# A change to a kernel

A Trainium2 kernel in raw Bass. Each change is traced through the code before it is run; then its result is given, and at the end why.

## The inputs

From the reference program:

~~~python
kernel_name = 'mk_recurrent_d2_jaxref_r8_f7e1cc'
~~~

The reference program's inputs, by name, type and shape:

~~~text
L0_attn_x: float32 [4, 256, 256]
L0_attn_Wq: float32 [256, 256]
L0_attn_Wk: float32 [256, 256]
L0_attn_Wv: float32 [256, 256]
L0_attn_Wo: float32 [256, 256]
L0_ffn_router_weight: float32 [16, 256]
L0_ffn_router_bias: float32 [16]
L0_ffn_gate_up_proj: float32 [16, 256, 512]
L0_ffn_gate_up_proj_bias: float32 [16, 512]
L0_ffn_down_proj: float32 [16, 256, 256]
L0_ffn_down_proj_bias: float32 [16, 256]
L1_attn_Wqk: float32 [256, 256]
L1_attn_bqk: float32 [256]
L1_attn_Wv: float32 [256, 256]
L1_attn_bv: float32 [256]
L1_attn_Wu: float32 [256, 256]
L1_attn_bu: float32 [256]
L1_attn_Wo: float32 [256, 256]
L1_attn_bo: float32 [256]
L1_attn_ln_g: float32 [256]
L1_attn_ln_b: float32 [256]
L1_ffn_router_w: float32 [256, 32]
L1_ffn_w_gate: float32 [32, 256, 96]
L1_ffn_w_up: float32 [32, 256, 96]
L1_ffn_w_down: float32 [32, 96, 256]
L1_ffn_ws_gate: float32 [256, 512]
L1_ffn_ws_up: float32 [256, 512]
L1_ffn_ws_down: float32 [512, 256]
~~~

## The kernel

This version passes the check below. Parts that the changes do not touch are left out, as marked.

~~~python
import concourse.bass as bass
from concourse import mybir
from contextlib import ExitStack
P = 128
D = 256
KD = D // P
TOK = 1024
NTT = TOK // P
TOPK = 4
HEADS, DH = 16, 16
BATCH, SEQ = 4, 256
HALF = 8
# ... lines 13 to 20 left out
NT0, NT1 = tiles_needed(E0), tiles_needed(E1)
# ... lines 22 to 38 left out
        for w, scale in ((0, -np.float32(DH) ** -0.5), (1, 1.0)):
# ... lines 40 to 44 left out
def build_program(nc, x, consts, wqkv0, wo0, wr0, rb0, gub0, dnb0, gu0, dn0,
                  wqvu1, b768, wo1, lnrow, bo1, wr1, gu1, dn1, wsgu, wsdn, out):
    f32, bf16, fp16, i32, u32 = mybir.dt.float32, mybir.dt.bfloat16, mybir.dt.float16, mybir.dt.int32, mybir.dt.uint32
    ALU, ACT, AX = mybir.AluOpType, mybir.ActivationFunctionType, mybir.AxisListType
    ctx = ExitStack()
    with ctx:
        def sb(name, shape, dt=f32):
            return ctx.enter_context(nc.sbuf_tensor(name, shape, dt))
        def sem(name):
            return ctx.enter_context(nc.semaphore(name))
        xn_dram = [nc.dram_tensor(f"xn_rows{n}", (TOK, D), f32, kind="Internal").ap() for n in (0, 1)]
        ys_dram = [nc.dram_tensor(f"sorted_rows{n}", (nt * P, D), f32, kind="Internal").ap()
# ... lines 57 to 69 left out
        big = sb("experts", [P, E0 * KD * 2 * F0 + E0 * KD * D])
# ... lines 71 to 92 left out
        til = sb("til", [P, 5120])
# ... lines 94 to 104 left out
        xg = til[:, 0:1024].rearrange("p (s n) -> p s n", s=4)
        xgT = til[:, 1024:1536].rearrange("p (s k t) -> p s k t", s=2, k=KD)
        gbuf = til[:, 1536:2048].rearrange("p (s n) -> p s n", s=2)
        ubuf = til[:, 2048:2560].rearrange("p (s n) -> p s n", s=2)
        sig = til[:, 2560:3072].rearrange("p (s n) -> p s n", s=2)
        hbuf = til[:, 3072:3584].rearrange("p (s n) -> p s n", s=2)
        hT = til[:, 3584:4096].rearrange("p (s k t) -> p s k t", s=2, k=KD)
        ybuf = til[:, 4096:5120].rearrange("p (s n) -> p s n", s=4)
        pr = [til[:, 384 * n:384 * (n + 1)] for n in range(6)]
# ... lines 114 to 120 stand in the diff
        shs = til[:, 2048:3072].rearrange("p (s t) -> p s t", s=2)
        a1T = til[:, 3072:3584].rearrange("p (s k t) -> p s k t", s=2, k=KD)
        fbuf = til[:, 3584:4096].rearrange("p (s n) -> p s n", s=2)
        fsig = til[:, 512:1024].rearrange("p (s n) -> p s n", s=2)
        rou = sb("rou", [P, 3584])
        oh = rou[:, 0:512].bitcast(bf16)
        sl4 = rou[:, 512:1536]
# ... lines 128 to 141 stand in the diff
        mv = sb("mv", [P, NTT, 2])
        sd = sb("sd", [P, NTT])
        rstd = sb("rstd", [P, NTT])
        lgt = sb("lgt", [P, NTT * E1])
        top = sb("top", [P, NTT, 8])
        topi = sb("topi", [P, NTT, 8], u32)
        topf = sb("topf", [P, NTT, TOPK])
        wraw = sb("wraw", [P, NTT, TOPK])
        wsum = sb("wsum", [P, NTT])
        wtop = sb("wtop", [P, NTT, TOPK])
# ... lines 152 to 155 left out
        slotf = sb("slotf", [P, NTT * TOPK])
        slotu = [sb(f"slotu{n}", [P, NTT * TOPK], u32) for n in (0, 1)]
        tile0 = sb("tile_base", [P, NTT * TOPK])
        gidx = sb("gidx", [P, NT1], u32)
        texcol = sb("texcol", [P, 1])
# ... lines 161 to 167 stand in the diff
        ps = ctx.enter_context(nc.psum_tensor("ps", [P, 8, 512], f32))
        psf = ps[:, :, :].rearrange("p b n -> p (b n)")
        s_x = [sem(f"x_in{h}") for h in range(2)]
        s_cst, s_wr, s_bias, s_wqkv, s_wo0, s_gu0, s_dn0, s_w1, s_wqvu1, s_small1, s_tab1 = map(sem, (
# ... lines 172 to 179 left out
        class Layer:
            def __init__(self, n):
# ... lines 182 to 195 left out
                self.wide_read = sem(f"wide_read{n}")
                self.wexp_out = sem(f"top_exps{n}")
                self.m_ready = sem(f"choices{n}")
                self.rank_done = sem(f"ranks_done{n}")
# ... lines 200 to 206 stand in the diff
                self.gu_done = sem(f"gate_up_done{n}")
                if n == 0:
                    self.g_ready = sem("gate_ready")
# ... lines 210 to 212 left out
                self.h_ready = sem(f"hidden_ready{n}")
                self.hT_done = sem(f"hidden_turned{n}")
                self.hT_ready = sem(f"hT_ready{n}")
# ... lines 216 to 241 stand in the diff
            "shared_up_done", "shared_sig", "shared_ready", "shared_down_done"))
        def ge(eng, s, v):
            if v > 0:
                eng.wait_ge(s, v)
        def run_steps(total, body, stages):
            for u in range(min(lag for lag, _, _ in stages), total + max(lag for lag, _, _ in stages)):
                for lag, every, work in stages:
                    v = u - lag
                    if v % every == 0 and 0 <= v < total:
                        work(v // every, v // every % (body // every))
        def run_tiles(s, stages, rows=()):
            body = 8 if s.n else 4
            def slot4(work):
                return lambda t, j: work(t, t % 4)
            tile_stages = [(lag, every, slot4(work)) for lag, every, work in stages]
            run_steps(s.NT, body, tile_stages + (list(rows) if s.n else []))
        def run_pairs(stages):
            run_steps(BATCH * HEADS // 2, BATCH * HEADS // 2, stages)
# ... lines 260 to 263 left out
        def _(sp):
            x_rows = x.rearrange("(t p) d -> p t d", p=P)
            for h, t in enumerate((slice(0, 4), slice(4, 8))):
                sp.dma_start(xr[:, t, :], x_rows[:, t, :]).then_inc(s_x[h], 16)
            sp.dma_start(cst[:, :], consts).then_inc(s_cst, 16)
            sp.dma_start(wqkv_sb[:, :, 3 * D:3 * D + E0], wr0).then_inc(s_wqkv, 16)
            sp.dma_start(wqkv_sb[:, :, 0:3 * D], wqkv0).then_inc(s_wqkv, 16)
            sp.dma_start(rb0_sb[:, :], rb0.partition_broadcast(P)).then_inc(s_wr, 16)
            sp.wait_ge(s_pool, 1)
            for j in range(3):
                sp.dma_start(bias_f[32 * j:32 * j + E0, 0:2 * F0], gub0).then_inc(s_bias, 16)
                sp.dma_start(bias_f[32 * j:32 * j + E0, 2 * F0:], dnb0).then_inc(s_bias, 16)
            for c in range(4):
                e = slice(c * 4, c * 4 + 4)
                sp.dma_start(gu0_sb.rearrange("p (e n) -> p e n", e=E0)[:, e, :], gu0[:, e, :]).then_inc(s_gu0, 16)
            for c in range(4):
                e = slice(c * 4, c * 4 + 4)
                sp.dma_start(dn0_sb.rearrange("p (e n) -> p e n", e=E0)[:, e, :], dn0[:, e, :]).then_inc(s_dn0, 16)
            def store_xn(s):
                for i in range(NTT):
                    sp.wait_ge(s.xn_ready, i + 1)
                    sp.dma_start(xn_dram[s.n][i * P:(i + 1) * P, :], xn[:, i, :]).then_inc(s.xn_stored, 16)
            def store_tiles(s):
                rows = ys_dram[s.n].rearrange("(t p) d -> t p d", p=P)
                def store(t, j):
                    sp.wait_ge(s.y_ready, t + 1)
                    sp.dma_start(rows[t], ybuf[:, j, :]).then_inc(s.y_stored[j], 16)
                for t in range(s.NT):
                    store(t, t % 4)
            sp.wait_ge(L[0].gu_done, 1)
            sp.dma_start(wo0_sb[:, :, :], wo0).then_inc(s_wo0, 16)
            sp.dma_start(b768_sb[:, :], b768.partition_broadcast(P)).then_inc(s_small1, 16)
            sp.dma_start(lnb_sb[:, :], lnrow[1:2, :].partition_broadcast(P)).then_inc(s_small1, 16)
            sp.wait_ge(L[0].wide_done, NTT)
            sp.dma_start(wqkv_sb[:, :, 0:3 * D], wqvu1).then_inc(s_wqvu1, 16)
            sp.dma_start(wqkv_sb[:, :, 3 * D:], wr1).then_inc(s_wqvu1, 16)
# ... lines 300 to 306 stand in the diff
            sp.dma_start(wsgu_sb, wsgu).then_inc(s_tab1, 16)
            sp.dma_start(wsdn_sb, wsdn).then_inc(s_tab1, 16)
            sp.dma_start(wo1_sb, wo1).then_inc(s_tab1, 16)
            sp.dma_start(lng_sb, lnrow[0:1, :].partition_broadcast(P)).then_inc(s_tab1, 16)
            sp.dma_start(bo1_sb, bo1.partition_broadcast(P)).then_inc(s_tab1, 16)
            store_xn(L[1])
            store_tiles(L[1])
            for i in range(NTT):
                sp.wait_ge(L[1].g_done, i + 1)
                sp.dma_start(out[i * P:(i + 1) * P, :], xr[:, i, :]).then_inc(s_out, 16)
            sp.wait_ge(s_out, 16 * NTT)
        @block.gpsimd
        def _(po):
            chain = [0]
            def link(ins):
                chain[0] += 1
                ins.then_inc(s_pool, 1)
                po.wait_ge(s_pool, chain[0])
            def gather_tiles(s):
                ge(po, s.xn_stored, 16 * NTT)
                po.wait_ge(s.lists, 1)
                def gather(t):
                    if t >= 4:
                        po.wait_ge(s.xgT_done, t - 3)
                    po.indirect_dma_start(xg[:, t % 4, :], None, xn_dram[s.n],
                                          bass.IndirectOffsetOnAxis(ap=gidx[:, t:t + 1], axis=0))\
                      .then_inc(s.xg_full[t % 4], 16)
# ... lines 334 to 339 stand in the diff
                for t in range(4, s.NT):
                    gather(t)
                    if s.n == 0 and t % 4 == 3 and t // 4 <= NTT:
                        rotate(t // 4 - 1, (t // 4 - 1) % 2, t // 4 - 1)
            def rotate(i, tt, n):
                ct, st = (cst[:, c + 2 * DH * tt:c + 2 * DH * (tt + 1)].rearrange("p (w d) -> p w d", w=2) for c in (C_COS, C_SIN))
                raw = qk_raw[:, bass.ds(i, 1), :].rearrange("p o (w h d) -> p (o w) h d", w=2, d=DH)
                half = DH // 2
                def wide(a, lo, hi):
                    return a[:, :, lo:hi].unsqueeze(2).broadcast_to([P, 2, HEADS, hi - lo])
                po.tensor_tensor(rtmp[:, :, :, 0:half], raw[:, :, :, half:DH], wide(st, 0, half), ALU.mult).then_inc(s_rst, 1)
                po.tensor_tensor(rtmp[:, :, :, half:DH], raw[:, :, :, 0:half], wide(st, half, DH), ALU.mult).then_inc(s_rst, 1)
                po.wait_ge(s_rst, n * 3 + 2)
                po.tensor_tensor(raw, raw, wide(ct, 0, DH), ALU.mult).then_inc(s_rst, 1)
# ... lines 354 to 366 stand in the diff
            link(po.memset(bias_f[:, :], 0.0))
            po.wait_ge(s_bias, 96)
            po.wait_ge(L[0].xn_ready, NTT)
            for j in range(3):
                rows = slice(32 * j, 32 * j + 32)
                if j < 2:
                    link(po.tensor_copy(bias_p[:, :], bias_f[:, :]))
                    link(po.tensor_copy(bias_bf[rows, :], bias_p[rows, :]))
                    link(po.tensor_tensor(bias_f[:, :], bias_f[:, :], bias_p[:, :], ALU.subtract))
                else:
                    po.tensor_copy(bias_bf[rows, :], bias_f[rows, :]).then_inc(s_bsp, 1)
                    po.wait_ge(s_bsp, 1)
            po.wait_ge(s_cst, 16)
# ... lines 380 to 406 stand in the diff
            ac.activation(rstd[:, 0:1], ones_e[:, 0:1], ACT.Sqrt)
            def turned(s, i):
                ac.wait_ge(s.xT_done, i + 1)
                ac.activation(s.xnT[:, :, i * P:(i + 1) * P],
                              ps[:, i % 2, 0:D].rearrange("p (k t) -> p k t", k=KD), ACT.Copy).then_inc(s.xnT_ready, 1)
            def narrow(s, i):
                ac.wait_ge(s.lg_read, i + 1)
                to = v_rows[:, i, :] if s.n == 0 else u1r[:, i, :]
                ac.activation(to, ps[:, 4 + i % 4, 0:D], ACT.Copy).then_inc(s.nar_read, 1)
            def wide(s, i):
                ac.wait_ge(s.wide_done, i + 1)
                if s.n == 0:
                    ac.activation(qk_raw[:, i, :], ps[:, 4 + i % 4, :], ACT.Copy).then_inc(s.wide_read, 1)
                else:
                    ac.activation(rows1[:, 0:2, i, :], ps[:, 4 + i % 4, :].rearrange("p (w n) -> p w n", w=2), ACT.Copy)\
                      .then_inc(s.wide_read, 1)
            def turn_and_project(s):
# ... lines 424 to 432 left out
                for i in range(NTT):
                    ac.wait_ge(s.eq_ready, i + 1)
                    ac.activation(bmat[:, i, :, 0:s.NT], eqt[:, i, :, 0:s.NT], ACT.Copy, scale=tokid[:, i:i + 1]).then_inc(s.b_ready, 1)
# ... lines 436 to 439 left out
            def top_exp(s):
                ac.wait_ge(s.lists, 3)
                ac.activation(wraw[:, :, :], wraw[:, :, :], ACT.Exp).then_inc(s.wexp_out, 1)
            def tiles(s):
                def turn(t, j):
# ... lines 445 to 449 left out
                def gate(t, j):
                    if s.n == 0:
                        ac.wait_ge(s.g_ready, t + 1)
                        ac.activation(sig[:, j % 2, 0:s.F], gbuf[:, j % 2, :], ACT.Sigmoid, scale=ALPHA)\
# ... lines 454 to 458 left out
                        ac.activation(sig[:, j % 2, 0:s.F], ps[:, 2 + j % 2, 0:s.F], ACT.Sigmoid)\
                          .then_inc(s.sig_ready, 1)
                def weigh(t, j):
# ... lines 462 to 468 stand in the diff
                    if i >= 1:
                        ac.wait_ge(s_rowm, i)
                    ac.activation(rowsig, rows1[:, 1:3, bass.ds(i, 1), :].rearrange("p w o n -> p (w o) n"), ACT.Sigmoid)\
# ... lines 472 to 474 left out
                run_tiles(s, [(0, 1, turn), (4, 1, weigh), (1, 1, gate)], [(3, 8, row_sigmoid)])
# ... lines 476 to 481 left out
            def stack(n, j):
                ac.wait_ge(s_stkT, n + 1)
                ac.activation(stk[:, n % 2, :, :], ps[:, 7, :].rearrange("p (w t) -> p w t", w=2), ACT.Copy).then_inc(s_stk, 1)
            def probs(half):
                def work(p, j):
                    h = 2 * p + half
                    ac.wait_ge(s_mx, h * 2 + 2)
                    for tt, cols in ((0, slice(0, P)), (1, slice(P, 3 * P))):
                        ins = ac.activation(pr[h % len(pr)][:, cols], pr[h % len(pr)][:, cols], ACT.Exp,
                                            bias=mxs[:, h % len(pr), tt:tt + 1], scale=-1.0)
                    ins.then_inc(s_exp, 1)
                return work
            def values(half):
                def work(b, j):
                    if b > 0:
                        ac.wait_ge(s_pv, 4 * b + 2 * half - 2)
                    ac.activation(vst[:, half, :, :, 0:DH], v_rows[:, bass.ds(b * 2, 2), HALF * DH * half:HALF * DH * (half + 1)]
                                  .rearrange("p t (h d) -> p t h d", d=DH), ACT.Copy).then_inc(s_vst, 1)
                return work
            def probs_turned_act(p, j):
                ac.wait_ge(s_pT, 2 * p + 2)
                if p >= 4:
                    ac.wait_ge(s_pv, p // 2 - 1)
                ac.activation(prT[2 * p % 8 + 1], ps[:, 5, 0:3 * P], ACT.Copy).then_inc(s_pTa, 1)
            def attended(n, j):
                ac.wait_ge(s_pv, n + 1)
                if n >= 2:
                    ac.wait_ge(s_oa, n // 2)
                ac.activation(otb[:, n % 2 * SEQ:(n % 2 + 1) * SEQ], ps[:, 6, n % 2 * SEQ:(n % 2 + 1) * SEQ], ACT.Copy).then_inc(s_otr, 1)
            def turned0(n, j):
# ... lines 512 to 519 stand in the diff
            ac.activation(sd[:, :], sd[:, :], ACT.Sqrt).then_inc(L[1].sd_ready, 1)
            turn_and_project(L[1])
            top_exp(L[1])
            tiles(L[1])
            ac.wait_ge(s_z, 3 * NTT)
            for b in range(BATCH):
                ac.activation(qexp[:, 2 * b:2 * b + 2, :], q1r[:, 2 * b:2 * b + 2, :], ACT.Exp).then_inc(s_qe, 1)
# ... lines 527 to 551 left out
            for i in range(NTT):
# ... lines 553 to 558 left out
                if i >= 2:
                    ac.wait_ge(s_gate1, i - 1)
                ac.activation(fsig[:, i % 2, :], f1r[:, i, :], ACT.Sigmoid).then_inc(L[1].fsig_ready, 1)
        @block.tensor
        def _(pe):
            now = [pe.alloc_register(f"expert_now{j}") for j in range(4)]
            before = [pe.alloc_register(f"expert_before{j}") for j in range(4)]
            def turn(s, i):
# ... lines 567 to 582 left out
            def wide(s, i):
                if i < 4:
                    pe.wait_ge(s.nar_read, i + 5)
                else:
                    pe.wait_ge(s.wide_read, i - 3)
# ... lines 588 to 591 left out
            def count(s, p):
# ... lines 593 to 597 left out
                if p == 0:
                    pe.matmul(ranks[:, 0, :], tri_bf[:, :], cnt[:, 0, :], start=True, stop=True)
                for j in (2 * p, 2 * p + 1):
                    pe.matmul(ranks[:, j + 1:, :], ones_bf[:, :], cnt[:, j, :].unsqueeze(1).broadcast_to([P, NTT - j, s.E]),
# ... lines 602 to 607 stand in the diff
            def place(s, i):
                pe.wait_ge(s.ab_ready, i + 1)
                pe.wait_ge(s.b_ready, i + 1)
                for k in range(TOPK):
                    mm = pe.matmul(ps[:, 2, 0:s.NT], amat[:, i, k, :], bmat[:, i, k, 0:s.NT],
                                   start=(i == 0 and k == 0), stop=(i == NTT - 1 and k == TOPK - 1))
                if i == NTT - 1:
                    mm.then_inc(s.rank_done, 1)
            def route(s):
                pe.wait_ge(s_cst, 16)
                for i in range(NTT + 1):
                    if i < NTT:
                        turn(s, i)
# ... lines 621 to 636 left out
            def tiles(s):
                pe.wait_ge(s.lists, 2)
# ... lines 639 to 642 left out
                def experts(g, j):
# ... lines 644 to 647 left out
                def turn(t, j):
# ... lines 649 to 654 left out
                def up(t, j):
# ... lines 656 to 666 left out
                    for k in range(KD):
                        mm = pe.matmul(ps[:, b0, 0:w], xgT[:, j % 2, k, :], gu[:, bass.ds(e * (KD * w) + k * w, w)],
                                       start=(s.n == 1 and k == 0), stop=(k == KD - 1))
                    mm.then_inc(s.gu_done, 1)
                def turn_h(t, j):
                    if t == 0:
                        pe.wait_ge(s.wide_read, NTT)
# ... lines 674 to 677 left out
                        mm = pe.transpose(ps[0:s.FP, 4 + j % 2, k * P:(k + 1) * P], hbuf[:, j % 2, k * s.FP:(k + 1) * s.FP], ident)
                    mm.then_inc(s.hT_done, 1)
                def down(t, j):
# ... lines 681 to 686 stand in the diff
                        pe.matmul(ps[:, 6 + j % 2, 0:D], selc[:, t:t + 1].broadcast_to([96, P]), dnb_bf,
                                  start=True, stop=False)
                    pe.wait_ge(s.hT_ready, t + 1)
                    for k in range(s.KF):
                        mm = pe.matmul(ps[:, 6 + j % 2, 0:D], hT[0:s.FP, j % 2, k, :],
# ... lines 692 to 698 stand in the diff
            pe.wait_ge(s_rope, NTT)
            def turn_stack(n, j):
                if n == 0:
# ... lines 702 to 704 left out
                if n >= 5 and n % 2 == 1:
                    pe.wait_ge(s_oTr, (n - 3) // 2)
                if n >= 8 and n % 4 == 0:
                    pe.wait_ge(s_s, n // 4 - 1)
# ... lines 709 to 734 left out
            def attend(n, j):
# ... lines 736 to 749 left out
                mm.then_inc(s_pv, 1)
            def turn_back(m, j):
                pe.wait_ge(s_otr, 2 * m + 2)
                pe.wait_ge(s_stk, min(2 * m + 5, 4 * BATCH))
                if m >= 1:
                    pe.wait_ge(s_oTr, m)
                if m >= 2 and m % 2 == 0:
                    pe.wait_ge(s_s, m // 2)
# ... lines 758 to 762 left out
            def turn_rows(m, j):
# ... lines 764 to 766 left out
                mm.then_inc(s_oT, 1)
            def project0(tt):
                def work(b, j):
                    if tt == 0:
                        pe.wait_ge(s_oTr, b * 2 + 2)
                        pe.wait_ge(s_stk, min(4 * b + 8, 4 * BATCH))
                    for k in range(KD):
                        mm = pe.matmul(ps[:, 7, tt * D:(tt + 1) * D], oTs[:, k, tt * P:(tt + 1) * P], wo0_sb[:, k, :],
                                       start=(k == 0), stop=(k == KD - 1))
                    if tt == 1:
                        mm.then_inc(s_wo, 1)
# ... lines 778 to 780 left out
            pe.wait_ge(s_s, BATCH)
# ... lines 782 to 801 left out
            def keys_values(b):
                if b == 0:
                    pe.wait_ge(L[1].y_ready, NT1)
# ... lines 805 to 837 left out
            for i in range(NTT + 1):
                if i < NTT:
                    shared_down(i)
                    pe.wait_ge(s_a1n, i + 1)
# ... lines 842 to 857 left out
        def _(ve):
            chain = [0]
            def link(ins):
                chain[0] += 1
                ins.then_inc(s_dve, 1)
                ve.wait_ge(s_dve, chain[0])
            def variances(s, h):
                ve.wait_ge(s_x[h], 16)
                for i in range(4 * h, 4 * h + 4):
                    ins = ve.bn_stats(bnst[:, i, :], xr[:, i, :])
                link(ins)
                for i in range(4 * h, 4 * h + 4):
                    ins = ve.bn_aggr(mv[:, i, :], bnst[:, i, :])
                link(ins)
                ve.tensor_scalar(sd[:, 4 * h:4 * h + 4], mv[:, 4 * h:4 * h + 4, 1], EPS, None, ALU.add).then_inc(s.ve_ready, 1)
# ... lines 873 to 878 left out
            def choices(s, p):
                E = s.E
# ... lines 881 to 884 left out
                for i in (2 * p, 2 * p + 1):
                    ve.wait_ge(s.nar_done, i + 1)
                    out_l = ps[:, 4 + i % 4, D:D + E]
                    if s.n == 0:
                        ve.tensor_tensor(lg[:, i, :], out_l, rb0_sb[:, :], ALU.add).then_inc(s.lg_read, 1)
# ... lines 890 to 892 left out
                for i in (2 * p, 2 * p + 1):
                    ins = ve.max(top[:, i, :], lg[:, i, :])
                link(ins)
                for i in (2 * p, 2 * p + 1):
                    ins = ve.max_index(topi[:, i, :], top[:, i, :], lg[:, i, :])
# ... lines 898 to 903 left out
                with nc.allow_low_precision("zeros and ones: a token's four experts differ"):
                    ve.tensor_reduce(mcnt[:, 0:NTT * E].rearrange("p (t e) -> p t e", e=E)[:, two, :],
                                     ohp.rearrange("p t k e -> p t e k"), AX.X, ALU.add).then_inc(s.m_ready, 1)
            def route(s):
                E, NT = s.E, s.NT
# ... lines 909 to 912 left out
                big = 1.5 * 2 ** 30
                for p in range(NTT // 2):
                    choices(s, p)
                ve.wait_ge(s.rank_done, 1)
# ... lines 917 to 928 left out
                for i in range(NTT):
                    pick = slice(i * TOPK, (i + 1) * TOPK)
                    ve.tensor_tensor(eqt[:, i, :, 0:NT], iota_t[:, 0:NT].unsqueeze(1).broadcast_to([P, TOPK, NT]),
                                     tile0[:, pick].unsqueeze(2).broadcast_to([P, TOPK, NT]), ALU.is_equal).then_inc(s.eq_ready, 1)
                    ve.tensor_tensor(amat[:, i, :, :], iota_m[:, :].unsqueeze(1).broadcast_to([P, TOPK, P]),
                                     slotf[:, pick].unsqueeze(2).broadcast_to([P, TOPK, P]), ALU.is_equal).then_inc(s.ab_ready, 1)
                link(ve.tensor_scalar(nts[:, 0:E], enda[:, 0:E], 1.0 / P, tokid[:, 0:1], ALU.mult, ALU.is_le))
                link(ve.tensor_reduce(texcol[:, :], nts[:, 0:E], AX.X, ALU.add))
                ve.tensor_scalar(texcol[:, :], texcol[:, :], float(E - 1), None, ALU.min).then_inc(s.ab_ready, 1)
                ve.wait_ge(s.rank_done, 2)
                ve.tensor_copy(gidx[:, 0:NT], ps[:, 2, 0:NT]).then_inc(s.lists, 1)
                ve.wait_ge(s.rank_done, 3)
                ins = ve.tensor_copy(texi[:, :], ps[:, 3, 384:384 + P])
                if s.n == 0:
                    ins = ve.tensor_scalar(selc[:, :], ps[0:96, 3, 384:384 + NT], pmod[0:96, :], None, ALU.is_equal)
                ins.then_inc(s.lists, 1)
                ve.scalar_tensor_tensor(out=slotu[s.n][:, :], in0=slotf[:, :], scalar=63.5, in1=tile0[:, :], op0=ALU.add, op1=ALU.add)
                ve.tensor_tensor(wraw[:, :, :], top[:, :, 0:TOPK], top[:, :, 0:1].broadcast_to([P, NTT, TOPK]), ALU.subtract)\
                  .then_inc(s.lists, 1)
                ve.wait_ge(s.wexp_out, 1)
                link(ve.tensor_reduce(wsum[:, :], wraw[:, :, :], AX.X, ALU.add))
# ... lines 950 to 955 stand in the diff
                    ve.wait_ge(s.gu_done, t + 1)
                    g, u = ps[:, 2 + j % 2, 0:F], ps[:, 2 + j % 2, F:2 * F]
                    if s.n == 0:
# ... lines 959 to 961 left out
                        ve.scalar_tensor_tensor(out=ubuf[:, j % 2, :], in0=ubuf[:, j % 2, :], scalar=1.0, in1=gbuf[:, j % 2, :],
                                                op0=ALU.add, op1=ALU.mult).then_inc(s.h1_ready, 1)
                        ve.wait_ge(s.h1_ready, t + 1)
                        ve.wait_ge(s.sig_ready, t + 1)
                    else:
                        ve.wait_ge(s.sig_ready, t + 1)
                        ve.tensor_tensor(gbuf[:, j % 2, 0:F], sig[:, j % 2, 0:F], g, ALU.mult).then_inc(s.h1_ready, 1)
# ... lines 969 to 971 left out
                    if s.n == 0:
                        ve.tensor_tensor(hbuf[:, j % 2, :], ubuf[:, j % 2, :], sig[:, j % 2, :], ALU.mult).then_inc(s.h_ready, 1)
                    else:
                        ve.tensor_tensor(hbuf[:, j % 2, 0:F], gbuf[:, j % 2, 0:F], u, ALU.mult).then_inc(s.h_ready, 1)
# ... lines 976 to 981 left out
                def row_bias(w):
                    def work(i, j):
                        row = rows1[:, w, bass.ds(i, 1), :].rearrange("p o n -> p (o n)")
                        ve.tensor_tensor(row, row, b768_sb[:, w * D:(w + 1) * D], ALU.add).then_inc(s_z, 1)
                    return work
                def row_silu(i, j):
# ... lines 988 to 993 stand in the diff
                    ve.wait_ge(s.nar_read, NTT)
                run_tiles(s, [(2, 1, turned), (1, 1, gate)],
                          [(0, 8, row_bias(0)), (1, 8, row_bias(1)), (2, 8, row_bias(2)), (5, 8, row_silu)])
            link(ve.memset(ones_e[:, :], 1.0))
# ... lines 998 to 1006 left out
            def smallest(p, j):
                for h in (2 * p, 2 * p + 1):
# ... lines 1009 to 1011 left out
                    for tt, cols in ((0, slice(0, P)), (1, slice(P, 3 * P))):
                        ve.tensor_tensor_reduce(out=pr[h % len(pr)][:, cols], in0=ps[:, h % 4, cols], in1=maskz[:, (1 - tt) * P:2 * P],
                                                scale=1.0, scalar=3.0e38, op0=ALU.add, op1=ALU.min,
                                                accum_out=mxs[:, h % len(pr), tt:tt + 1]).then_inc(s_mx, 1)
            def probs_turned(p, j):
                ve.wait_ge(s_pT, 2 * p + 1)
                if p >= 4:
                    ve.wait_ge(s_pv, p // 2 - 1)
                ve.tensor_copy(prT[2 * p % 8], ps[:, 4, 0:3 * P]).then_inc(s_pTr, 1)
            def scale_rows(n, j):
                ve.wait_ge(s_oa, n + 1)
                o = ps[:, 7, :].rearrange("p (t h d) -> p t h d", t=2, d=32)
                ve.reciprocal(rec[:, :, :], o[:, :, :, DH]).then_inc(s_rec, 1)
# ... lines 1025 to 1048 stand in the diff
                ve.scalar_tensor_tensor(out=fsil, in0=fsil, scalar=0.5, in1=ps[:, 7, :].rearrange("p (t n) -> p t n", t=2),
                                        op0=ALU.mult, op1=ALU.mult).then_inc(s_s, 1)
            def add_residual(b, j):
                ve.wait_ge(s_s, b + 1)
                rows = xr[:, bass.ds(b * 2, 2), :]
                ve.tensor_tensor(rows, rows, fsil, ALU.add).then_inc(s_x1, 1)
            def row_stats(b, j):
                ve.wait_ge(s_x1, b + 1)
# ... lines 1057 to 1065 stand in the diff
            link(ins)
            ve.tensor_scalar(sd[:, :], mv[:, :, 1], EPS, None, ALU.add).then_inc(L[1].ve_ready, 1)
            rows_normal(L[1], 0, NTT, 1)
            route(L[1])
            tiles(L[1])
            def elu(b):
                two = slice(2 * b, 2 * b + 2)
                ve.wait_ge(s_qe, b + 1)
                link(ve.tensor_scalar(qexp[:, two, :], qexp[:, two, :], 1.0, -1.0, ALU.min, ALU.add))
                ve.scalar_tensor_tensor(out=q1r[:, two, :], in0=q1r[:, two, :], scalar=0.0, in1=qexp[:, two, :],
                                        op0=ALU.max, op1=ALU.add).then_inc(s_row1, 1)
            def shared(n):
                ve.wait_ge(s_shsig, n + 1)
                link(ve.tensor_tensor(shs[:, n % 2, :], shs[:, n % 2, :], ps[:, n % 2, :], ALU.mult))
                ve.tensor_tensor(shg[:, n // 4, n % 4, :], shs[:, n % 2, :], ps[:, 2 + n % 2, :], ALU.mult).then_inc(s_shr, 1)
            elu(0)
            elu(1)
            for what, n in MIXED:
# ... lines 1084 to 1087 left out
                elif what == "keys":
# ... lines 1089 to 1091 left out
                    ve.tensor_tensor(kvb[:, n % 2, :, :], ps[:, 6 + n % 2, 0:D].rearrange("p (g n) -> p g n", g=2),
                                     bdiag.unsqueeze(1).broadcast_to([P, 2, P]), ALU.mult).then_inc(s_kvr, 1)
                else:
                    ve.wait_ge(s_a1, n + 1)
                    for tt in range(2):
                        ins = ve.bn_stats(bnst[:, 2 * n + tt, :], a1r[:, 2 * n + tt, :])
                    ins.then_inc(s_bn1, 1)
            ve.wait_ge(s_bn1, BATCH)
            for i in range(NTT):
                ins = ve.bn_aggr(mv[:, i, :], bnst[:, i, :])
            link(ins)
            ve.tensor_scalar(sd[:, :], mv[:, :, 1], EPS, None, ALU.add).then_inc(L[1].ve_ready, 1)
# ... lines 1104 to 1107 left out
            def mark(ins):
                chain[0] += 1
                ins.then_inc(s_dve, 1)
# ... lines 1111 to 1114 left out
                done["scale", i] = mark(ve.tensor_tensor(a1r[:, i, :], a1r[:, i, :], lng_sb, ALU.mult))
            def affine_shift(i):
                ve.wait_ge(s_dve, done["scale", i])
                done["shift", i] = mark(ve.tensor_tensor(a1r[:, i, :], a1r[:, i, :], lnb_sb[:, :], ALU.add))
            def affine_gate(i):
                ve.wait_ge(s_dve, done["shift", i])
                ve.tensor_tensor(a1r[:, i, :], a1r[:, i, :], u1r[:, i, :], ALU.mult).then_inc(s_a1n, 1)
            def finish_bias(i):
                ve.wait_ge(s_wo1, i + 1)
                ve.tensor_tensor(fbuf[:, i % 2, :], ps[:, i % 2, 0:D], bo1_sb, ALU.add).then_inc(s_s1, 1)
            def finish_gate(i):
                ve.wait_ge(s_s1, i + 1)
                ve.wait_ge(s_gate1, i + 1)
                done["gate", i] = mark(ve.tensor_tensor(fbuf[:, i % 2, :], fbuf[:, i % 2, :], f1r[:, i, :], ALU.mult))
            def finish_add(i):
                ve.wait_ge(s_dve, done["gate", i])
                ve.tensor_tensor(xr[:, i, :], xr[:, i, :], fbuf[:, i % 2, :], ALU.add).then_inc(L[1].g_done, 1)
            for i in (0, 2):
                shared(6 + i // 2)
                for step in (affine_scale, affine_shift, affine_gate):
                    step(i)
# ... lines 1136 to 1155 stand in the diff
                    ve.tensor_tensor(f1r[:, i - 1, :], f1r[:, i - 1, :], fsig[:, (i - 1) % 2, :], ALU.mult).then_inc(s_gate1, 1)
                for affine, finish in ((affine_scale, finish_bias), (affine_shift, finish_gate), (affine_gate, finish_add)):
                    if i + 4 < NTT:
# ... lines 1159 to 1161 left out
def kernel(**inputs):
# ... lines 1163 to 1168 left out
    def experts(w):
# ... lines 1170 to 1203 left out
~~~

## The check

Each version is built for the chip and then run in the instruction-level simulator with its race detector on. The run must end, and the outputs must be finite and agree with the reference within bounds. A version can fail by a data race, a semaphore race, a deadlock, NaN or inf, wrong values, a read of memory that it has not written, or a refusal by the build. The simulator fills memory that was never written with NaN and refuses most reads of bytes that still belong to an earlier tile. The race detector takes semaphore waits and drains, with what follows from them, as order. Queue order serves between TensorE's matmuls and transposes, except in the row-tile case below; on another engine it does not order a compute instruction's write after an earlier compute instruction's read, whatever the distance. It also counts as data races, when nothing orders them, two engines on one PSUM bank and 32-partition quadrant, reads included; two matmuls from different row tiles of one tiling mode into one bank and quadrant; and two Pool instructions in which different Q7 cores both read or both write the same 16 partitions, the cores being counted from each operand's start partition. A wait on an engine's compute instruction covers its earlier compute instructions. Most reads of SBUF or PSUM bytes last written under another tensor's name are refused, padding included.

## Change 1, to the kernel above

~~~diff
--- before.py
+++ after.py
@@ -114,7 +114,6 @@
         prT = [til[:, 384 * n:384 * (n + 1)] for n in range(6, 9)] + [att[:, 6144 + 384 * n:6144 + 384 * (n + 1)] for n in range(5)]
         otb = til[:, 3584:4096]
         oTs = xn[:, 4:6, :]
-        fsum = til[:, 4608:5120].rearrange("p (t n) -> p t n", t=2)
         ftanh = xn[:, 0:2, :]
         fsil = xn[:, 2:4, :]
         shg = big[:, 6144:10240].rearrange("p (h m t) -> p h m t", h=2, m=4)
@@ -128,14 +127,12 @@
         amat = rou[:, 1536:3584].bitcast(fp16).rearrange("p (i k n) -> p i k n", i=NTT, k=TOPK)
         bmat = til[:, 2048:3072].bitcast(fp16).rearrange("p (i k n) -> p i k n", i=NTT, k=TOPK)
         eqt = til[:, 3072:4096].bitcast(fp16).rearrange("p (i k n) -> p i k n", i=NTT, k=TOPK)
-        cg = rou[:, 0:2048].rearrange("p (s k n) -> p s k n", s=2, k=TOPK)
-        csum0 = til[:, 4096:4608]
-        csum = rou[:, 2048:2560]
+        wb = til[:, 4096:4864].bitcast(fp16).rearrange("p (s k n) -> p s k n", s=2, k=TOPK)
+        fsum = rou[:, 0:2048].rearrange("p (t n) -> p t n", t=NTT)
         vst = rou[:, 2048:3072].rearrange("p (s t h d) -> p s t h d", s=2, t=2, h=HALF)
-        cf = rou[:, 2560:3072].rearrange("p (s n) -> p s n", s=2)
         rtmp = rou[:, 3072:3584].rearrange("p (w h d) -> p w h d", w=2, d=DH)
         bias_f, bias_p = til[0:96, 0:768], til[0:96, 768:1152].bitcast(bf16)
-        f1r = big[:, 0:2048].rearrange("p (t n) -> p t n", t=NTT)
+        f1r = fsum
         a1r = big[:, 2048:4096].rearrange("p (t n) -> p t n", t=NTT)
         qexp = big[:, 4096:6144].rearrange("p (t n) -> p t n", t=NTT)
         bnst = sb("bnst", [P, NTT, 6])
@@ -161,7 +158,8 @@
         nmr = sb("nmr", [P, NTT])
         texi = sb("texi", [P, P], i32)
         selc = sb("selc", [96, NT0], bf16)
-        idx4 = sb("idx4", [P, 2, TOPK], u32)
+        wq = sb("wq", [P, NTT * TOPK, 3], fp16)
+        wtile = sb("wtile", [P, NT1])
         stk = sb("stk", [P, 2, 2, SEQ])
         mxs = sb("mxs", [P, 6, 2])
         rec = sb("rec", [P, 2, HALF])
@@ -200,7 +198,7 @@
                 self.eq_ready = sem(f"tiles_equal{n}")
                 self.ab_ready = sem(f"onehots_ready{n}")
                 self.b_ready = sem(f"tokens_by_tile{n}")
-                self.lists = sem(f"lists_owners_logits_weights{n}")
+                self.lists = sem(f"lists_owners_logits_weights_placed{n}")
                 self.xg_full = [sem(f"gathered{n}_{j}") for j in range(4)]
                 self.xgT_done = sem(f"gathered_turned{n}")
                 self.xgT_ready = sem(f"xgT_ready{n}")
@@ -216,26 +214,25 @@
                 self.y_done = sem(f"down_done{n}")
                 self.y_ready = sem(f"weighted_ready{n}")
                 self.y_stored = [sem(f"weighted_stored{n}_{j}") for j in range(4)]
-                self.icol4 = sem(f"index_rows{n}")
-                self.cg_full = [sem(f"four_rows{n}_{j}") for j in range(2)]
                 if n == 1:
                     self.f_ready = sem("expert_sum_ready")
                     self.fsig_ready = sem("expert_sum_sigmoid")
                     self.g_done = sem("block_rows_ready")
         L = [Layer(0), Layer(1)]
         (s_rope, s_vst, s_stkT, s_stk, s_sc, s_mx, s_exp, s_pT, s_pTr, s_pTa, s_pv, s_otr, s_oa, s_rec, s_on,
-         s_oT, s_oTr, s_wo, s_s, s_f, s_fe, s_sil) = map(sem, (
+         s_oT, s_oTr, s_wo, s_s, s_fe, s_sil) = map(sem, (
             "rope_done", "v_columns_ready", "stack_turned",
             "stack_ready", "scores_done", "min_ready", "probs_ready", "probsT_done", "probsT_ready", "probsT_ready_act", "half_attended",
             "attn_copied", "attn_turned_back", "recip_ready", "attn_ready", "attnT_done", "attnT_ready",
-            "wo_done", "s_read", "expert_sum", "half_tanh", "gated"))
+            "wo_done", "s_read", "half_tanh", "gated"))
+        s_four = [sem(f"four_rows_{j}") for j in range(4)]
         s_x1 = sem("x1_ready")
         s_x1n = sem("x1_stats")
         s_nmr = sem("shift_ready")
         s_a1h = sem("a1_normalised")
         s_rst = sem("rope_steps")
-        s_bn1, s_a1n, s_rowm, s_qe, s_f1, s_gate1 = map(sem, (
-            "stats1_ready", "a1_gated", "rows_gated", "q_exp", "routed_sum", "gate1_ready"))
+        s_bn1, s_a1n, s_rowm, s_qe, s_gate1 = map(sem, (
+            "stats1_ready", "a1_gated", "rows_gated", "q_exp", "gate1_ready"))
         s_z, s_e, s_row1, s_qT1, s_qT1r, s_kv, s_kvr, s_o1, s_a1, s_a1T, s_a1Tr, s_wo1, s_s1, s_shd, s_shsig, s_shr, s_sdn = map(sem, (
             "z_ready", "zfun_ready", "rows1_ready", "q1T_done", "q1T_ready", "kv_done", "kv_ready", "o1_done",
             "a1_ready", "a1T_done", "a1T_ready", "wo1_done", "s1_ready",
@@ -300,7 +297,7 @@
             store_tiles(L[0])
             sp.wait_ge(L[0].y_done, NT0)
             for c in range(8):
-                sp.wait_ge(s_f, c + 3)
+                sp.wait_ge(s_pv, 2 * c + 1)
                 e = slice(c * 4, c * 4 + 4)
                 sp.dma_start(gu1_sb.rearrange("p (e n) -> p e n", e=E1)[:, e, :], gu1[:, e, :]).then_inc(s_w1, 16)
                 sp.dma_start(dn1_sb.rearrange("p (e n) -> p e n", e=E1)[:, e, :], dn1[:, e, :]).then_inc(s_w1, 16)
@@ -334,6 +331,7 @@
                 for t in range(4):
                     gather(t)
                 if s.n == 0:
+                    po.wait_ge(s.lists, 5)
                     po.memset(vst[:, :, :, :, DH:DH + 1], 1.0)
                     po.memset(vst[:, :, :, :, DH + 1:], 0.0)
                     po.wait_ge(s.wide_read, NTT)
@@ -354,13 +352,14 @@
                 po.wait_ge(s_rst, n * 3 + 3)
                 po.tensor_tensor(raw, raw, rtmp[:, :, :, :], ALU.add).then_inc(s_rope, 1)
                 po.wait_ge(s_rope, n + 1)
-            def gather_back(s, i, j):
-                po.tensor_copy(idx4[:, j, :], slotu[s.n][:, bass.ds(i * TOPK, TOPK)]).then_inc(s.icol4, 1)
-                po.wait_ge(s.icol4, i + 1)
-                for k in range(TOPK):
-                    po.indirect_dma_start(cg[:, j, k, :], None, ys_dram[s.n],
-                                          bass.IndirectOffsetOnAxis(ap=idx4[:, j, k:k + 1], axis=0))\
-                      .then_inc(s.cg_full[j], 16)
+            def gather_back(s):
+                for g in range(NTT // 4):
+                    for k in range(TOPK):
+                        for i in range(4 * g, 4 * g + 4):
+                            ge(po, s_four[i % 4], 64 * (2 * s.n + g) + 16 * k)
+                            po.indirect_dma_start(fsum[:, i, :], None, ys_dram[s.n],
+                                                  bass.IndirectOffsetOnAxis(ap=slotu[s.n][:, i * TOPK + k:i * TOPK + k + 1], axis=0),
+                                                  compute_op=ALU.add if k >= 1 else ALU.bypass).then_inc(s_four[i % 4], 16)
             def tiles_stored(s):
                 for j in range(4):
                     po.wait_ge(s.y_stored[j], 16 * ((s.NT - j + 3) // 4))
@@ -380,27 +379,11 @@
             po.tensor_scalar(iota_m[:, :], iota, -63.5, None, ALU.add).then_inc(s_tab, 1)
             po.tensor_scalar(iota_t[:, :], iota[:, 0:P // 2], float(P), None, ALU.mult).then_inc(s_tab, 1)
             gather_tiles(L[0])
-            def fetch(b, j):
-                if b >= 1:
-                    po.wait_ge(s_f, b * 2 + j + 1)
-                po.tensor_copy(idx4[:, j, :], slotu[0][:, bass.ds(b * 2 * TOPK + j * TOPK, TOPK)]).then_inc(L[0].icol4, 1)
-                po.wait_ge(L[0].icol4, b * 2 + j + 1)
-                for k in range(TOPK):
-                    po.indirect_dma_start(cg[:, j, k, :], None, ys_dram[0],
-                                          bass.IndirectOffsetOnAxis(ap=idx4[:, j, k:k + 1], axis=0)).then_inc(L[0].cg_full[j], 16)
             tiles_stored(L[0])
-            po.wait_ge(L[0].lists, 4)
-            for b in range(BATCH):
-                fetch(b, 0)
-                fetch(b, 1)
+            gather_back(L[0])
             gather_tiles(L[1])
             tiles_stored(L[1])
-            po.wait_ge(L[1].lists, 4)
-            gather_back(L[1], 0, 0)
-            gather_back(L[1], 1, 1)
-            for i in range(2, NTT):
-                po.wait_ge(s_f1, i - 1)
-                gather_back(L[1], i, i % 2)
+            gather_back(L[1])
         @block.scalar
         def _(ac):
             ac.wait_ge(s_dve, 1)
@@ -462,7 +445,9 @@
                     ac.wait_ge(s.y_done, t + 1)
                     if t >= 4:
                         ac.wait_ge(s.y_stored[j], (t - j) * 4)
-                    ac.activation(ybuf[:, j, :], ps[:, 6 + j % 2, 0:D], ACT.Copy)\
+                    if t == 0:
+                        ac.wait_ge(s.lists, 5)
+                    ac.activation(ybuf[:, j, :], ps[:, 6 + j % 2, 0:D], ACT.Copy, scale=wtile[:, t:t + 1])\
                       .then_inc(s.y_ready, 1)
                 def row_sigmoid(i, j):
                     ac.wait_ge(s_z, i * 3 + 3)
@@ -512,8 +497,9 @@
                 ac.wait_ge(s_oT, n + 1)
                 ac.activation(oTs[:, n % 2, :], ps[:, 7, 0:SEQ], ACT.Copy).then_inc(s_oTr, 1)
             def gate_tanh(b, j):
-                ac.wait_ge(s_f, b * 2 + 4)
-                ac.activation(ftanh, fsum, ACT.Tanh, scale=0.5).then_inc(s_fe, 1)
+                for i in (2 * b, 2 * b + 1):
+                    ac.wait_ge(s_four[i % 4], 64 * (b // 2 + 1))
+                ac.activation(ftanh, fsum[:, 2 * b:2 * b + 2, :], ACT.Tanh, scale=0.5).then_inc(s_fe, 1)
             run_pairs([(0, 8, values(0)), (4, 8, values(1)), (-1, 2, stack), (0, 1, probs(0)), (8, 4, turned0), (2, 1, probs_turned_act), (0, 1, probs(1)),
                        (4, 2, attended), (10, 8, gate_tanh)])
             ac.wait_ge(L[1].ve_ready, 1)
@@ -602,6 +588,14 @@
                               start=(j == 0), stop=False)
                 if p == NTT // 2 - 1:
                     pe.matmul(ranks[:, 1:NTT, :], tri_bf[:, :], cnt[:, 1:, :], start=False, stop=True).then_inc(s.rank_done, 1)
+            def place_weights(s, i):
+                if i == 0:
+                    pe.wait_ge(s.wide_read, NTT)
+                pe.wait_ge(s.ab_ready, NTT + 2 + i)
+                for k in range(TOPK):
+                    mm = pe.matmul(ps[:, 7, D:D + 3 * s.NT], amat[:, i, k, :], wb[:, i % 2, k, 0:3 * s.NT],
+                                   start=(i == 0 and k == 0), stop=(i == NTT - 1 and k == TOPK - 1))
+                mm.then_inc(s.rank_done, 1)
             def tile_experts(s):
                 pe.wait_ge(s.ab_ready, NTT + 1)
                 pe.matmul(ps[:, 3, 384:384 + P], texcol[:, :].broadcast_to([P, P]), ident, start=True, stop=True).then_inc(s.rank_done, 1)
@@ -681,6 +675,8 @@
                     e = pe.snap((now if j == 0 else before)[j], min_val=0, max_val=s.E - 1)
                     if t >= 2:
                         pe.wait_ge(s.y_ready, t - 1)
+                    if t == 1:
+                        pe.wait_ge(s.lists, 5)
                     if t == 0 and s.n == 0:
                         pe.wait_ge(s_dn0, 64)
                     if s.n == 0:
@@ -692,7 +688,11 @@
                                        dn[0:s.FP, bass.ds(e * (s.KF * D) + k * D, D)],
                                        start=(s.n == 1 and k == 0), stop=(k == s.KF - 1))
                     mm.then_inc(s.y_done, 1)
-                run_tiles(s, [(0, 1, turn), (1, 1, up), (0, 4, experts), (2, 1, turn_h), (3, 1, down)])
+                def weights(t, j):
+                    if t == 0:
+                        for i in range(NTT):
+                            place_weights(s, i)
+                run_tiles(s, [(0, 1, turn), (1, 1, up), (0, 4, experts), (2, 1, weights), (2, 1, turn_h), (3, 1, down)])
             route(L[0])
             tiles(L[0])
             pe.wait_ge(s_wo0, 16)
@@ -950,6 +950,26 @@
                 link(ve.reciprocal(wsum[:, :], wsum[:, :]))
                 ve.tensor_tensor(wtop[:, :, :], wraw[:, :, :], wsum[:, :].unsqueeze(2).broadcast_to([P, NTT, TOPK]), ALU.mult)\
                   .then_inc(s.lists, 1)
+            def weights(s):
+                NT = s.NT
+                scale = 2.0 ** 15
+                rest, w = tile0, wtop[:, :, :].rearrange("p t k -> p (t k)")
+                with nc.allow_low_precision("the weights in three parts of fp16, exact to fp32"):
+                    ve.wait_ge(s.lists, 4)
+                    link(ve.tensor_scalar(wq[:, :, 0], w, scale, None, ALU.mult))
+                    link(ve.scalar_tensor_tensor(out=rest[:, :], in0=w, scalar=scale, in1=wq[:, :, 0], op0=ALU.mult, op1=ALU.subtract))
+                    link(ve.tensor_copy(wq[:, :, 1], rest[:, :]))
+                    link(ve.tensor_tensor(wq[:, :, 2], rest[:, :], wq[:, :, 1], ALU.subtract))
+                for i in range(NTT):
+                    if i >= 2:
+                        ve.wait_ge(s.rank_done, 3 + i - 1)
+                    ve.tensor_tensor(wb[:, i % 2, :, 0:3 * NT].rearrange("p k (a t) -> p k a t", a=3),
+                                     eqt[:, i, :, 0:NT].unsqueeze(2).broadcast_to([P, TOPK, 3, NT]),
+                                     wq[:, i * TOPK:(i + 1) * TOPK, :].unsqueeze(3).broadcast_to([P, TOPK, 3, NT]),
+                                     ALU.mult).then_inc(s.ab_ready, 1)
+                ve.wait_ge(s.rank_done, 3 + NTT)
+                link(ve.tensor_reduce(wtile[:, 0:NT], ps[:, 7, D:D + 3 * NT].rearrange("p (a t) -> p t a", a=3), AX.X, ALU.add))
+                ve.tensor_scalar(wtile[:, 0:NT], wtile[:, 0:NT], 1.0 / scale, None, ALU.mult).then_inc(s.lists, 1)
             def tiles(s):
                 F = s.F
                 def gate(t, j):
@@ -988,6 +1008,7 @@
                     ve.wait_ge(s_e, i + 1)
                     vu = rows1[:, 1:3, bass.ds(i, 1), :].rearrange("p w o n -> p (w o) n")
                     ve.tensor_tensor(vu, vu, rowsig, ALU.mult).then_inc(s_rowm, 1)
+                weights(s)
                 if s.n == 1:
                     ve.wait_ge(s_small1, 32)
                     ve.wait_ge(s.wide_read, NTT)
@@ -1025,24 +1046,9 @@
                 ve.wait_ge(s_rec, n + 1)
                 ve.tensor_tensor(ost.rearrange("p t (h d) -> p t h d", d=DH), o[:, :, :, 0:DH],
                                  rec[:, :, :].unsqueeze(3).broadcast_to([P, 2, HALF, DH]), ALU.mult).then_inc(s_on, 1)
-            def total(j):
-                def work(b, _):
-                    ve.wait_ge(L[0].cg_full[j], b * 64 + 64)
-                    ve.wait_ge(s_f, b * 2 + j + 2)
-                    ve.wait_ge(L[0].lists, 4)
-                    w = wtop[:, 2 * b + j, :]
-                    link(ve.tensor_scalar(csum0[:, 0:D], cg[:, j, 0, :], w[:, 0:1], None, ALU.mult))
-                    for k in range(1, TOPK):
-                        ins = ve.scalar_tensor_tensor(out=csum0[:, k % 2 * D:(k % 2 + 1) * D] if k < TOPK - 1 else fsum[:, j, :],
-                                                      in0=cg[:, j, k, :], scalar=w[:, k:k + 1],
-                                                      in1=csum0[:, (k - 1) % 2 * D:((k - 1) % 2 + 1) * D], op0=ALU.mult, op1=ALU.add)
-                        if k < TOPK - 1:
-                            link(ins)
-                    ins.then_inc(s_f, 1)
-                return work
             def gate0(b, j):
                 ve.wait_ge(s_fe, b + 1)
-                ve.scalar_tensor_tensor(out=fsil, in0=ftanh, scalar=1.0, in1=fsum, op0=ALU.add, op1=ALU.mult).then_inc(s_sil, 1)
+                ve.scalar_tensor_tensor(out=fsil, in0=ftanh, scalar=1.0, in1=fsum[:, 2 * b:2 * b + 2, :], op0=ALU.add, op1=ALU.mult).then_inc(s_sil, 1)
             def residual(b, j):
                 ve.wait_ge(s_sil, b + 1)
                 ve.wait_ge(s_wo, b + 1)
@@ -1057,9 +1063,7 @@
                 for tt in range(2):
                     ve.bn_stats(bnst[:, bass.ds(b * 2 + tt, 1), :].rearrange("p o n -> p (o n)"),
                                 xr[:, bass.ds(b * 2 + tt, 1), :].rearrange("p o n -> p (o n)")).then_inc(s_x1n, 1)
-            ve.sem_inc(s_f, 2)
-            run_pairs([(0, 1, smallest), (2, 1, probs_turned), (7, 4, scale_rows), (6, 8, total(0)), (8, 8, total(1)),
-                       (11, 8, gate0), (14, 8, residual), (15, 8, add_residual), (15, 8, row_stats)])
+            run_pairs([(0, 1, smallest), (2, 1, probs_turned), (7, 4, scale_rows), (11, 8, gate0), (14, 8, residual), (15, 8, add_residual), (15, 8, row_stats)])
             ve.wait_ge(s_x1n, NTT)
             for i in range(NTT):
                 ins = ve.bn_aggr(mv[:, i, :], bnst[:, i, :])
@@ -1136,20 +1140,8 @@
                     step(i + 1)
             for i in range(NTT + 2):
                 if i < NTT:
-                    ve.wait_ge(L[1].cg_full[i % 2], 64 * (i // 2 + 1))
-                    if i == 0:
-                        ve.wait_ge(L[1].lists, 4)
-                    w = wtop[:, i, :]
-                    link(ve.tensor_scalar(csum[:, 0:D], cg[:, i % 2, 0, :], w[:, 0:1], None, ALU.mult))
-                    for k in range(1, TOPK):
-                        ins = ve.scalar_tensor_tensor(out=csum[:, k % 2 * D:(k % 2 + 1) * D] if k < TOPK - 1 else f1r[:, i, :],
-                                                      in0=cg[:, i % 2, k, :], scalar=w[:, k:k + 1],
-                                                      in1=csum[:, (k - 1) % 2 * D:((k - 1) % 2 + 1) * D], op0=ALU.mult, op1=ALU.add)
-                        if k < TOPK - 1:
-                            link(ins)
-                    ins.then_inc(s_f1, 1)
                     ve.wait_ge(s_sdn, i + 1)
-                    ve.wait_ge(s_f1, i + 1)
+                    ve.wait_ge(s_four[i % 4], 64 * (2 + i // 4 + 1))
                     ve.tensor_tensor(f1r[:, i, :], f1r[:, i, :], ps[:, 4 + i % 2, 0:D], ALU.add).then_inc(L[1].f_ready, 1)
                 if 1 <= i <= NTT:
                     ve.wait_ge(L[1].fsig_ready, i)
~~~

### Trace

1. Hunks in order.
- `fsum` leaves `til[4608:5120]` for `rou[:, 0:2048]` (8 rows of 256); `f1r = fsum`; `cg`, `csum0`, `csum`, `cf` go. `wb` is `til[4096:4864]` as fp16.
- `idx4` goes; `wq` (fp16) and `wtile` are new.
- `lists` gets a fifth increment; `icol4`, `cg_full`, `s_f`, `s_f1` go; `s_four[0..3]` are new.
- SP paces the layer-1 loads by `s_pv`.
- Pool: wait `lists` 5 before the `vst` memset; `gather_back` accumulates by DMA; `fetch` goes.
- ACT: `weigh` scales by `wtile`; `gate_tanh` waits `s_four`.
- PE: `place_weights` into bank 7, columns 256 up; `down(1)` waits `lists` 5.
- DVE: `weights(s)` added, `total` removed, last loop shortened.

2. Counts in `weights`. Before it `rank_done` is 3 (ranks, place, owners) and `ab_ready` is NTT+1 = 9. `place_weights(i)` waits `NTT + 2 + i` = 10+i, and DVE's i-th `wb` write makes exactly that. DVE at i=2 waits `3 + i - 1` = 4, the end of `place_weights(0)`, the last reader of slot 0. At i=7 it waits 9, the end of `place_weights(5)`. The last wait is 11 and eight matmul groups bring 3 to 11. These agree.

3. Sizes. `wb` holds 768 words = 1536 fp16 = 2 x 4 x 192. `iota_t` covers 64 tiles, so 3*NT is at most 192, and 256+192 = 448 columns fit bank 7. Each operand of the `wb` product has three free dims, which the three-pattern tensor_tensor takes. The read uses "(a t)" with a outermost, as the write did. `wq` and `wtile` add a few hundred bytes and `idx4` gives 32 back.

4. Does `place_weights` deadlock? DVE runs `weights(s)` before any `gate`. ACT at u=0 does turn(0), at u=1 turn(1), then blocks in gate(0) on `g_ready`. PE at u=2 does turn(2), up(1), then weights. Those need gathers 0 to 2, which Pool issues before its new `po.wait_ge(s.lists, 5)`, and ACT's turns 0 and 1, issued before the block. The rest of turn's and up's waits are left out. PE's wait `wide_read` NTT comes from ACT work before its tiles. No cycle shows; in layer 1 ACT's gate needs only PE for its first two tiles.

5. Bank 7 sharing. Earlier wide outputs (banks 4+i%4) are closed by `pe.wait_ge(s.wide_read, NTT)`. One start flag opens the group at i=0,k=0, and nothing else on PE comes between its matmuls. `down(1)` is the first later user of bank 7; its start would meet DVE's read, but it waits `lists` 5, incremented after the linked reduce. down(0) uses bank 6.

6. Aliases of `wb` and `eqt`. `ybuf` slots 0 to 2 cover `wb`; ACT's t=0 write waits `lists` 5. `eqt` (`til[3072:4096]`) lies under `hbuf` and `hT`, written after `weights` and after the wait for 11. In layer 1, `wb` follows layer 0's stores: `tiles_stored`, then `s_four`, `s_fe` and DVE. Some views of `til` are left out, so further tenants of 4096:4864 cannot be checked.

7. `amat` lives longer now. `vst` and `rtmp` lie inside it. The memset and the rotations on Pool come after `lists` 5, hence after the last `place_weights`. ACT's `vst` writes are in the attention phase. `fsum` covers `oh`, `sl4` and the start of `amat`; its first DMA follows `tiles_stored`, whose stores need `y_ready`, which needs `lists` 5.

8. `rest = tile0`: could it destroy a value still needed? `slotu` reads `tile0` before the third `lists` increment, and `ve.wait_ge(s.lists, 4)` covers that read. Layer 1 rebuilds it.

9. Numbers. A weight of at most 1 becomes at most 32768, inside fp16. Three 11-bit parts carry fp32's 24 bits. Each slot receives one token, so the PSUM sums do not mix weights; empty slots get 0 times a finite row. The down bias is in the PSUM before scaling, as the weight formerly multiplied the stored row. The `wb` product lies outside `allow_low_precision`, but it is no reduction; the reduction to `wtile` is fp32. `scale=` as a per-partition column with Copy has the form of `tokid[:, i:i + 1]`.

10. Accumulating DMAs. The Trainium skill says an accumulate must wait for the earlier DMA's semaphore and be issued from GpSimd. For n=0, g=0 the waits are 0, 16, 32, 48 on `s_four[i%4]`; g=1 begins at 64; n=1 runs from 128 to 256. One DMA per semaphore is in flight. ACT's 64 and 128, and DVE's 192 and 256, match the group ends. `slotu` columns have the form of `gidx[:, t:t + 1]`.

11. Does removing `total` open a race on `ftanh`? The old `s_f` wait placed ACT's write b after DVE's `gate0(b-1)`. Now, at ACT u=8b+10, probs has waited for `s_mx` of pair 8b+10 (pair 31 for b=3). DVE increments it after `gate0(b-1)` at u=8b+3 (27 for b=3). The wait covers earlier DVE instructions.

12. The lost links also separated DVE's own writes after reads. `fsil`: `row_stats(b-1)` waits `s_x1` before `gate0(b)`. `rec`: `scale_rows(n)` waits `s_oa`; PE's `turn_back` waits `s_oTr` m, from ACT after `s_oT` of `turn_rows(m-1)`, which consumes the attention rows; its wait on them is left out. So that one is closed only as far as printed.

13. Last loop: `finish_bias(i)` rewrites `fbuf[i%2]` after `finish_add(i-2)` read it. `finish_gate(i-1)` between them waits `s_s1` of `finish_bias(i-1)`, issued after that add. Closed. `fsig` stays behind `s_gate1`.

14. SP: `2 * c + 1` ends at 15; attention consumers use `s_pv` up to 16. Reads of the layer-0 experts are closed by `y_done` NT0. The targets `gu1_sb` and `dn1_sb` are left out, but the old pace also began amid attention.

15. No printed line gives a fault. The riskiest accesses are the repeated accumulates into `fsum`, closed by `ge(po, s_four[i % 4], ...)`, and the `ftanh` rewrite, closed by probs' `s_mx` wait. Unseen aliases and the `rec` chain leave some doubt. The forecast is a pass.

Verdict before the run: it passes the check (chance of passing: 78 in 100).

### Result

The version passed the check.

## Why change 1 passed

A near version failed with a data race:

~~~text
RaceCondition: Single-core race (core 0)
WRITE(til) without proper synchronization with prior op WRITE(til) which is Activation instruction #434, but this WRITE is only synchronized with Activation instructions through #431.
Prior Instruction I-2073 : ACT Activation wait:S[gate_up_done1]>=1 out=[dt.float32@til_set+2560:[[5120, 128], [1, 96]]] in=[dt.float32@ps_set+1024:[[4096, 128], [1, 96]], 0, 1, 0] func=ActivationFunctionType.Sigmoid  update:S[sigmoid_ready1]++1
[cut]
~~~

From that version to this one:

~~~diff
--- before.py
+++ after.py
@@ -128,5 +128,5 @@
         bmat = til[:, 2048:3072].bitcast(fp16).rearrange("p (i k n) -> p i k n", i=NTT, k=TOPK)
         eqt = til[:, 3072:4096].bitcast(fp16).rearrange("p (i k n) -> p i k n", i=NTT, k=TOPK)
-        wb = til[:, 2048:2816].bitcast(fp16).rearrange("p (s k n) -> p s k n", s=2, k=TOPK)
+        wb = til[:, 4096:4864].bitcast(fp16).rearrange("p (s k n) -> p s k n", s=2, k=TOPK)
         fsum = rou[:, 0:2048].rearrange("p (t n) -> p t n", t=NTT)
         vst = rou[:, 2048:3072].rearrange("p (s t h d) -> p s t h d", s=2, t=2, h=HALF)
~~~

The riskiest placement is `wb`, which DVE writes and PE reads while the layer's tile pipeline is already running. Here `wb = til[:, 4096:4864]` lies under `ybuf` slots 0 to 2. Their first writer, ACT in `weigh`, meets `if t == 0: ac.wait_ge(s.lists, 5)`, and DVE makes the fifth increment only after `ve.wait_ge(s.rank_done, 3 + NTT)`, so after all `wb` writes and reads.

The near version differs only in `til[:, 2048:2816]`, under `ubuf` and the start of `sig`. In layer 1 ACT's gate writes `sig` on `gate_up_done1>=1` alone, and PE runs `up(0)` a round before `weights`. The message names that write: ACT Sigmoid, 96 columns from `til` 2560. Slot 1 of `wb` there spans 2432 to 2816, so it overlaps. The later WRITE is cut, but only the address of `wb` differs from the version that passed, and DVE's product is the only writer of `wb`, so it is that product. In layer 0 the gate waits `g_ready` instead, which DVE's gate, issued after `weights(s)`, likely raises (that line is left out).

The rule, from the check and the message: writes to the same bytes by two engines need a wait between them.

The trace in hindsight. The forecast was right. Step 6 named it: "ACT's t=0 write waits `lists` 5" is a wait that protects the new place of `wb`. Step 4 also held the fact behind the near failure, "in layer 1 ACT's gate needs only PE", though the trace did not join it to the choice of address. The counts agree on a recount: `rank_done` 3 to 11, `ab_ready` 10+i, `s_four` up to 256. Steps 4, 6, 12 and 14 left doubts on omitted lines: turn's and up's waits, other views of `til`, the `rec` chain, and the `gu1_sb` and `dn1_sb` targets. The pass settles these for the check only; nothing was run on a chip.

To carry over. When scratch is laid over a shared buffer inside a running pipeline, list every engine's first write to those bytes in each layer, and check that its wait follows the scratch's last use. A gate that waits in one layer may wait on less in the next.
